# A change to a kernel

A Trainium2 kernel in raw Bass. Each change is traced through the code before it is run; then its result is given, and at the end why.

## The inputs

The reference program's inputs, by name, type and shape:

~~~text
x: float32 [2, 512, 256]
ctx_1024: float32 [2, 1024, 256]
mask_BxS2_if0: int32 [2, 1024]
g_xattn: float32 [4]
g_ffn: float32 [4]
L0_xattn_Wk: float32 [256, 256]
L0_xattn_bk: float32 [256]
L0_xattn_Wv: float32 [256, 256]
L0_xattn_bv: float32 [256]
L0_xattn_Wq: float32 [256, 256]
L0_xattn_bq: float32 [256]
L0_xattn_Woff: float32 [80, 256]
L0_xattn_boff: float32 [80]
L0_xattn_Wo: float32 [256, 256]
L0_xattn_bo: float32 [256]
L0_ffn_rhs: float32 [256, 256]
L1_xattn_Wq: float32 [16, 256, 8]
L1_xattn_Wk: float32 [16, 256, 8]
L1_xattn_Wv: float32 [16, 256, 8]
L1_xattn_Wo: float32 [128, 256]
L1_ffn_Wg: float32 [256, 8]
L1_ffn_bg: float32 [8]
L1_ffn_W1: float32 [8, 256, 1024]
L1_ffn_W2: float32 [8, 1024, 256]
L2_xattn_Wq: float32 [256, 256]
L2_xattn_bq: float32 [256]
L2_xattn_Wk: float32 [256, 256]
L2_xattn_bk: float32 [256]
L2_xattn_Wv: float32 [256, 256]
L2_xattn_bv: float32 [256]
L2_xattn_Wo: float32 [256, 256]
L2_xattn_bo: float32 [256]
L2_ffn_w1_w: float32 [1024, 256]
L2_ffn_w1_s: float32 [1024]
L2_ffn_w2_w: float32 [1024, 256]
L2_ffn_w2_s: float32 [1024]
L2_ffn_h1_w: float32 [1024, 1024]
L2_ffn_h1_s: float32 [1024]
L2_ffn_h2_w: float32 [1024, 1024]
L2_ffn_h2_s: float32 [1024]
L2_ffn_w3_w: float32 [256, 1024]
L2_ffn_w3_s: float32 [256]
L3_xattn_Wq: float32 [256, 32]
L3_xattn_bq: float32 [32]
L3_xattn_Wk: float32 [256, 32]
L3_xattn_bk: float32 [32]
L3_xattn_Wv: float32 [256, 32]
L3_xattn_bv: float32 [32]
L3_xattn_Wo: float32 [32, 256]
L3_xattn_bo: float32 [256]
L3_ffn_W_r: float32 [256, 256]
L3_ffn_W_k: float32 [256, 256]
L3_ffn_W_v: float32 [256, 256]
L3_ffn_mu_r: float32 [256]
L3_ffn_mu_k: float32 [256]
~~~

## The kernel

This version passes the check below. Parts that the changes do not touch are left out, as marked.

~~~python
from contextlib import ExitStack
import concourse.bass as bass
from concourse import mybir
F32 = mybir.dt.float32
BF16 = mybir.dt.bfloat16
F32R = mybir.dt.float32r
I32 = mybir.dt.int32
ALU = mybir.AluOpType
ACT = mybir.ActivationFunctionType
AX = mybir.AxisListType
P = 128
D = 256
DC = D // P
B = 2
S = 512
M = 1024
T = B * S
NT = T // P
QT = S // P
CT = B * M
NCT = CT // P
CH = 512
# ... lines 23 to 25 left out
HK = H0 * NK
# ... lines 27 to 30 left out
ROWS = M + S + 8
ATT = {1: (16, 8, 256 ** -0.5), 2: (16, 16, 0.25), 3: (8, 4, 1.0 / float(32.0 ** 0.5))}
HG = 2
KT = M // P
PARTS = 2
# ... lines 36 to 41 stand in the diff
GROUP0 = {l: sum(NGROUPS[i] for i in range(1, l)) for l in range(1, 5)}
EW = {l: ATT[l][0] * ATT[l][1] for l in ATT}
EC = {l: max(1, EW[l] // P) for l in ATT}
PREP0 = {l: sum(EC[i] * CT // CH for i in range(1, l)) for l in range(1, 5)}
QCH0 = {l: sum(EC[i] * T // CH for i in range(1, l)) for l in range(1, 5)}
GEN_STEPS = M // WIN - 1
GEN_LINKS = 10
def keys_and_queries(gi):
# ... lines 50 to 55 stand in the diff
    l = next(l for l in ATT if k < PREP0[l + 1])
    j = k - PREP0[l]
    return l, min(P, EW[l]), j // (CT // CH), j % (CT // CH)
LN_AT = {0: 0, 2: 1, 3: 2, 4: 3, 5: 4, 6: 5, 7: 6}
# ... lines 60 to 69 stand in the diff
WEIGHTS_AT = 4
WEIGHT_SLOTS = (2, 6)
LN_HOLDS = {3: 8, 4: 60, 5: 22, 6: 12, 7: 16}
# ... lines 73 to 78 stand in the diff
LATE_LOADS = 2 + 3 * 2 + 2 * 3
STORE_LAG = 3
PBUFS = 4
KCHUNKS = PREP0[4]
PREP_BANKS = (2, 3, 4, 5)
VW = sum(EW.values())
V0 = {l: sum(EW[i] for i in range(1, l)) for l in ATT}
# ... lines 86 to 97 left out
def schedule(l):
    steps, turns, u, total = [], 0, 0, NGROUPS[l] * HALVES
    batch = NGROUPS[l] // B
    finish = {}
    for b in range(B - 1):
        first = (b + 1) * batch * KT + CTX_SLOT + 3
        for i, step in enumerate([("heads", (b, c)) for c in range(EC[l])] + [("out", (b, i)) for i in range(2)]):
            finish[first + FINISH_EVERY * i] = step
# ... lines 106 to 112 stand in the diff
        turns += 1
    def maxima(upto):
        nonlocal u
        while u < min(upto, total):
            turn("max", u)
# ... lines 118 to 135 stand in the diff
            maxima(LEAD + HG * sl - sl % 2)
            if u == total and LEAD + HG * (sl - 1) >= total:
                for _ in range(TAIL_HOLDS):
                    turn("hold")
            steps.append(("score", g, kt))
            maxima(LEAD + HG * sl)
            if sl % 2 and sl >= VALUES_LAG:
                steps.append(("values", (sl - VALUES_LAG) // KT, (sl - VALUES_LAG) % KT // 2))
# ... lines 144 to 162 stand in the diff
    for i in range(2):
        turn("out", (B - 1, i))
    return steps
E_MOE, F_MOE = 8, 1024
# ... lines 167 to 171 left out
UP_PER_BANK = CH // CAP
MOE_BUFS = 3
F_GLU = 1024
NF = F_GLU // P
GC = F_GLU
UP_FS = GC // (2 * DC * P)
# ... lines 178 to 197 left out
def build(nc, io):
    with ExitStack() as ctx:
        def sb(name, shape, dt=F32):
            return ctx.enter_context(nc.sbuf_tensor(name, shape, dt))
        def sem(name):
            return ctx.enter_context(nc.semaphore(name))
        st_bank = [ctx.enter_context(nc.psum_tensor(f"st_bank{i}", [P, 2, CH], F32)) for i in range(2)]
        bank = [st_bank[i // 2][:, i % 2, :] for i in range(4)]
        bank += [ctx.enter_context(nc.psum_tensor(f"bank{i}", [P, CH], F32))[:, :] for i in range(4, 8)]
        kv_table = nc.dram_tensor("kv_table", [B, ROWS, 2 * D], F32).ap()
        kparts = {l: nc.dram_tensor(f"kparts{l}", [ATT[l][0] * ATT[l][1], PROD, CT], F32).ap() for l in ATT}
        qparts = {l: nc.dram_tensor(f"qparts{l}", [ATT[l][0] * ATT[l][1], PROD, T], F32).ap() for l in ATT}
# ... lines 210 to 212 left out
        xn = sb("xn", [P, NT, D])
        xnT = sb("xnT", [P, DC, T])
        with nc.sbuf_tensor("ctxT", [P, DC, CT], F32) as ctxT:
            pass
        g_x = [sb(f"g_x{i}", [P, DC, T], F32R) for i in range(2)]
        scan_buf = [ctxT[:, i // 2, i % 2 * GC:(i % 2 + 1) * GC] for i in range(GLU_RAW)]
        scan_bits = ctxT[:, 1, GC:2 * GC].bitcast(I32)
        ident = sb("ident", [P, P])
        identb = sb("identb", [P, P], BF16)
        onesf = sb("onesf", [P, P])
        onesb = sb("onesb", [P, P], BF16)
        zero_row = sb("zero_row", [P, D // 2])
        before = sb("before", [P, P], BF16)
# ... lines 226 to 232 stand in the diff
        gf = sb("gf", [P, 4])
        ARENA = 31 * 1024
        with nc.sbuf_tensor("arena", [P, ARENA], F32) as arena:
            pass
        g_a = [[sb(f"g_a{i}{j}", [P, NF, CH], F32R) for j in range(2)] for i in range(2)]
        g_w = [[sb(f"g_w{i}{j}", [P, GC], F32R) for j in range(2)] for i in range(2)]
        g_w3 = [sb(f"g_w3{j}", [P, NF, D], F32R) for j in range(2)]
        GLU_WORDS = 4 * NF * CH + 4 * GC + 2 * NF * D
        arena_rest = sb("arena_rest", [P, ARENA - GLU_WORDS])
        class Region:
            def __init__(self, at=0):
                self.at = at
            def take(self, shape, dt=F32):
                n = 1
                for s in shape:
                    n *= s
                words = n if dt in (F32, F32R, I32) else (n + 1) // 2
                ap = arena[:, self.at:self.at + words]
                self.at += words
                assert self.at <= ARENA, self.at
                if dt != F32:
                    ap = ap.bitcast(dt)
                if len(shape) == 2:
                    ap = ap.rearrange("p (a b) -> p a b", a=shape[0])
                elif len(shape) == 3:
                    ap = ap.rearrange("p (a b c) -> p a b c", a=shape[0], b=shape[1])
                elif len(shape) == 4:
                    ap = ap.rearrange("p (a b c d) -> p a b c d", a=shape[0], b=shape[1], c=shape[2])
                return ap
# ... lines 262 to 272 left out
        chain_dve, chain_act, chain_pool = sem("chain_dve"), sem("chain_act"), sem("chain_pool")
# ... lines 274 to 292 left out
        prep_st = [sem(f"prep_st{i}") for i in range(PBUFS)]
        qp_mm, qp_hi, qp_lo = sem("qp_mm"), sem("qp_hi"), sem("qp_lo")
        qp_st = [sem(f"qp_st{i}") for i in range(2)]
# ... lines 296 to 304 stand in the diff
        lg_mm, lg_exp_in, lg_exp, mask_ready, den_mm, gate_ready = (sem(n) for n in (
            "lg_mm", "lg_exp_in", "lg_exp", "mask_ready", "den_mm", "gate_ready"))
        zero_ready, slots_zeroed = sem("zero_ready"), sem("slots_zeroed")
# ... lines 308 to 324 left out
        var_ready, rstd_ready = sem("var_ready"), sem("rstd_ready")
# ... lines 326 to 361 left out
        assert r3.at <= w0q_at
# ... lines 363 to 365 left out
        a_iref = a_W[:, 6].rearrange("p a j -> p (a j)").bitcast(I32)
        a_ref = a_W[:, 7].rearrange("p a j -> p (a j)")
        a_ipos = a_W[:, 5].rearrange("p a j -> p (a j)")[:, 0:NT * WIN + NT].bitcast(I32)
# ... lines 369 to 383 stand in the diff
        mw1 = [r.take([DC, F_MOE]) for _ in range(MOE_BUFS)]
        mw2 = [r.take([FM, D]) for _ in range(MOE_BUFS)]
        r = Region()
# ... lines 387 to 396 left out
        sums = [r.take([2 * E_MOE]) for _ in range(4)]
# ... lines 398 to 422 left out
        i8wq, i8wT = r.take([DC, D], BF16), r.take([DC, D], BF16)
        i8wr, i8wsc = r.take([DC]), r.take([DC])
        assert r.at <= kv0_at + 4 * 2 * D
# ... lines 426 to 431 stand in the diff
            return bank[QT_BANKS[t // 2]][:, t % 2 * D:(t % 2 + 1) * D]
        block = ctx.enter_context(nc.Block())
# ... lines 434 to 436 left out
            def link(self, ins):
                self.n += 1
                ins.then_inc(self.s, 1)
                self.eng.wait_ge(self.s, self.n)
        def bc(ap, shape):
            return ap.to_broadcast(shape)
        def by_row(prod):
            return prod.rearrange("p j e -> p (j e)").rearrange("p (e j) -> p e j", j=WIN)
        def expert_part(eng, e, part):
            i, half = e % MOE_BUFS, part % 2
            if part < 2:
                eng.dma_start(mw1[i][:, half], io["w1"][e][half * P:(half + 1) * P, :]).then_inc(unit_w[i], 16)
# ... lines 449 to 464 left out
        def _(sp):
            def ld(dst, src, s):
                sp.dma_start(dst, src).then_inc(s, 16)
            def rows(a):
# ... lines 469 to 511 left out
            def general_windows(col, tiles):
                with sp.If(uncovered):
                    if col == 0 and tiles[0] == 0:
                        for n in range(NCT - 4, NCT):
                            sp.wait_ge(table_written[n % 4], 16 * table_dmas(n))
                        for b in range(B):
                            sp.dma_start(kv_table[b, BACK + M:BACK + M + S, :], kv_table[b, BACK:BACK + S, :]).then_inc(table_written[0], 16)
# ... lines 519 to 548 left out
            def load_rows(l, g, dst, src, cols):
                H, dh, _ = ATT[l]
                gi, h0 = GROUP0[l] + g, (g % (H // HG)) * HG
# ... lines 552 to 565 stand in the diff
                    sp.wait_ge(kq_clear, cleared(l, g))
                else:
# ... lines 568 to 582 stand in the diff
                keys_load(l, 0)
            def attention_loads(l):
                ng = NGROUPS[l]
                for g in range(min(KQ_BUFS, ng)):
# ... lines 587 to 643 left out
            for slots in (slot_in, slot_out):
                sp.dma_start(slots.rearrange("(p a) d -> p (a d)", p=P).rearrange("p (k d) -> p k d", d=D // 2),
                             bc(zero_row[:].unsqueeze(1), [P, SLOT_ROWS // P * 2, D // 2])).then_inc(slots_zeroed, 16)
# ... lines 647 to 657 left out
        def _(pool):
# ... lines 659 to 662 left out
            pool.tensor_copy(identb[:], ident[:]).then_inc(consts_ready, 1)
            pool.memset(onesf[:], 1.0).then_inc(consts_ready, 1)
# ... lines 665 to 667 left out
            for l in ATT:
                pool.memset(vaug[l][:].rearrange("p t h e -> p (t h) e")[:, :, ATT[l][1]], 1.0).then_inc(ones_rows, 1)
            def inverse_deviation(stage, batches=range(B)):
                for b in batches:
                    tiles = slice(b * QT, (b + 1) * QT)
                    pool.wait_ge(var_ready, B * stage + b + 1)
                    ch.link(pool.tensor_scalar(rstd[:, tiles], mv[:, tiles, 1], EPS_LN, None, ALU.add))
                    pool.tensor_tensor(rstd[:, tiles], rstd[:, tiles], minus_half[:, tiles], ALU.pow).then_inc(rstd_ready, 1)
            pool.memset(zero_row[:], 0.0).then_inc(zero_ready, 1)
            pool.wait_ge(consts_ready, 5)
# ... lines 678 to 683 stand in the diff
                t = n % NT
                pool.wait_ge(win_ld[n % NWIN], 16 * (n // NWIN + 1))
                if n >= 2:
                    pool.wait_ge(prod_used, n - 1)
                if n < NT:
                    pool.wait_ge(q0_ready, t // 2 + 1)
                    pool.tensor_tensor(a_prod[n % 2], a_win[n % NWIN], bc(a_q0[:, t, :].unsqueeze(1), [P, WIN, D]), ALU.mult).then_inc(prod_ready, 1)
                else:
# ... lines 692 to 727 stand in the diff
                attention(l)
                inverse_deviation(2 * l + 1, [B - 1])
                if l == 2:
                    for h in range(2):
                        for f in range(NF):
# ... lines 733 to 739 stand in the diff
                    pool.wait_ge(slots_ready, 1)
# ... lines 741 to 747 stand in the diff
        @block.scalar
        def _(act):
            ch = Chain(act, chain_act)
            def ln_evac(stage, halves=range(2)):
                for i in (h * DC + c for h in halves for c in range(DC)):
                    c, h = i % 2, i // 2
                    act.wait_ge(xnT_mm, LN_AT[stage] * 4 + i + 1)
                    act.activation(xnT[:, c, h * CH:(h + 1) * CH], bank[i], ACT.Copy).then_inc(xnT_ready, 1)
            def ctx0_evac(b):
                act.wait_ge(prod_ready, 2 * NT - 1)
                for c in range(DC):
                    act.wait_ge(ctxT_mm, b * DC + c + 1)
                    act.activation(xnT[:, c, b * CH:(b + 1) * CH], bank[b * DC + c], ACT.Copy).then_inc(ctxT_ready, 1)
# ... lines 761 to 767 left out
            def kv0_copy(n):
                act.wait_ge(kv0_mm, n + 1)
                act.wait_ge(table_written[n % 4], 16 * table_dmas(n - 4))
                act.activation(a_kv0[n % 4], bank[4 + n % 2], ACT.Copy).then_inc(kv0_ready, 1)
            def tokens0_evac(b):
                for c in range(DC):
                    act.wait_ge(xnT_mm, DC * b + c + 1)
                    act.activation(xnT[:, c, b * CH:(b + 1) * CH], bank[LN0_BANKS[b][c]], ACT.Copy).then_inc(xnT_ready, 1)
            def queries0_evac(b):
                for c in range(DC):
                    act.wait_ge(qT0_mm, DC * b + c + 1)
                    act.activation(a_qT0[:, c, b * CH:(b + 1) * CH], bank[QT0_BANKS[b][c]], ACT.Identity, bias=a_bq0T[:, c:c + 1]).then_inc(qT0_ready, 1)
            def query_rows(b):
                for i in range(b * QT // 2, (b + 1) * QT // 2):
                    act.wait_ge(q0_mm, i + 1)
                    act.activation(a_q0[:, 2 * i:2 * i + 2, :].rearrange("p t d -> p (t d)"), bank[QT_BANKS[i]], ACT.Copy).then_inc(q0_ready, 1)
            def row_weights(t):
# ... lines 785 to 787 left out
                act.activation(a_W[:, t], a_W[:, t], ACT.Relu, scale=-1.0, bias=onesf[:, 0:1]).then_inc(w_ready, 1)
# ... lines 789 to 817 left out
            act.activation(a_sc[:, 0:QT], a_sc[:, 0:QT], ACT.Exp, scale=0.5 * HD0 ** -0.5).then_inc(exp0_ready, 1)
# ... lines 819 to 824 left out
            def store_parts(k):
                l, n, c, q = chunk_of(k)
                parts, rows = a_parts[k % PBUFS][0:n].bitcast(F32), kparts[l][c * P:c * P + n, :, q * CH:(q + 1) * CH]
                act.wait_ge(prepk_lo, k + 1)
                act.dma_start(rows[:, 0:PARTS], parts).then_inc(prep_st[k % PBUFS], 16)
                act.dma_start(rows[:, PARTS], parts[:, 0]).then_inc(prep_st[k % PBUFS], 16)
            def prepare(k):
# ... lines 832 to 837 left out
                src, dst = bank[PREP_BANKS[k % 4]][0:n, :], a_parts[k % PBUFS][0:n, 0]
# ... lines 839 to 847 left out
            for k in range(KCHUNKS):
                prepare(k)
                if k == 5:
                    act.wait_ge(sub0_ready, 2)
                    act.activation(a_sc[:, QT:], a_sc[:, QT:], ACT.Exp, scale=0.5 * HD0 ** -0.5).then_inc(exp0_ready, 1)
# ... lines 853 to 857 left out
            act.wait_ge(ctxn_ready, 2 * NT)
            act.wait_ge(zero_ready, 1)
# ... lines 860 to 867 stand in the diff
            for i in range(DC):
                act.wait_ge(i8_tr, i + 1)
                act.activation(i8wT[:, i, :], bank[i][:, 0:D // 2].bitcast(BF16), ACT.Copy).then_inc(i8_qT, 1)
            act.wait_ge(i8_bc, 1)
            act.activation(i8sc_bc, bank[OUT0_BANKS[0]][:, 0:D], ACT.Copy).then_inc(i8_qT, 1)
            def i8_tokens_evac(b):
                for c in range(DC):
                    act.wait_ge(i8_tr, DC * (b + 1) + c + 1)
                    act.activation(i8xT[:, c, b * CH:(b + 1) * CH], bank[b * DC + c][:, 0:CH // 2].bitcast(BF16), ACT.Copy).then_inc(i8_qT, 1)
            def q_store(l, k, i):
# ... lines 878 to 880 left out
                rows, copies = qparts[l][c * P:c * P + n, :, q * CH:(q + 1) * CH], 1 if i else PARTS
                act.dma_start(rows[:, PARTS:] if i else rows[:, 0:PARTS],
                              bc(qph[k % 2][i][0:n].bitcast(F32).unsqueeze(1), [n, copies, CH])).then_inc(qp_st[k % 2], 16)
# ... lines 884 to 894 left out
            def attention(l):
                H, dh, scale = ATT[l]
# ... lines 897 to 903 left out
                for step in schedule(l):
                    if step[0] == "late tokens":
                        ln_evac(2, [1])
# ... lines 907 to 919 stand in the diff
                        if sl >= PROBS:
                            act.wait_ge(pv_mm, (sl - PROBS) // 2 + 1)
                        act.wait_ge(st_mm, sl + 1)
                        act.activation(prob[sl % PROBS], st_bank[sl % 2][:], ACT.Exp, scale=scale).then_inc(exp_ready, 1)
                        if kt in WEIGHT_SLOTS and g >= WEIGHTS_AT:
                            i = (g - WEIGHTS_AT) * len(WEIGHT_SLOTS) + WEIGHT_SLOTS.index(kt)
# ... lines 926 to 929 left out
                    elif step[0] == "copy":
                        gi = GROUP0[l] + step[1]
                        act.wait_ge(pv_mm, KT // 2 * (gi + 1))
                        if gi >= 2:
                            act.wait_ge(pv_tr, gi // 2)
                        act.activation(pvs[gi % 2], bank[7][:, 0:D], ACT.Copy).then_inc(pv_evac, 1)
                    elif step[0] == "heads":
                        _, (b, c), place = step
                        act.wait_ge(ctxT_mm, CTX_BANKS0[l] + b * EC[l] + c + 1)
                        act.activation(xnT[0:n, c, b * CH:(b + 1) * CH], bank[TURN_BANKS[place % 3]][0:n, :], ACT.Copy).then_inc(ctxT_ready, 1)
# ... lines 940 to 993 left out
            for i in range(B * DC):
                h, c = i // DC, i % DC
                act.wait_ge(rk_mm, i + 1)
                act.activation(kact[:, c, h * CH:(h + 1) * CH], bank[i], ACT.Relu).then_inc(rk_act, 1)
# ... lines 998 to 1001 left out
        def _(pe):
# ... lines 1003 to 1065 left out
            pe.matmul(bank[3][:, 0:B], onesf[:], a_mpart, start=True, stop=True).then_inc(sum_mm, 1)
# ... lines 1067 to 1147 left out
            def query_product(l, j):
# ... lines 1149 to 1151 left out
                for i in range(DC):
                    ins = pe.matmul(bank[j][0:n, :], w[l]["q"][:, i, c * P:c * P + n], xnT[:, i, q * CH:(q + 1) * CH], start=(i == 0), stop=(i == DC - 1))
                ins.then_inc(qp_mm, 1)
            def attention(l):
                H, dh, _ = ATT[l]
# ... lines 1157 to 1160 left out
                        query_product(l, j)
                    hold_clock(QUERY_HOLDS[l], 4)
                else:
# ... lines 1164 to 1170 stand in the diff
                    if kind == "hold":
                        return max_fin, GROUP0[l] + 1
                    if kind == "max":
                        return max_red, GROUP0[l] * HALVES + what + 1
                    if kind == "heads":
# ... lines 1176 to 1183 stand in the diff
                    gi, rows = GROUP0[l] + g, slice(hh * HALF_P, (hh + 1) * HALF_P)
                    if u % HALVES == 0:
                        pe.wait_ge(kq_clear, cleared(l, g))
# ... lines 1187 to 1215 stand in the diff
                    b, h0 = g // (H // HG), (g % (H // HG)) * HG
                    sl = gi * KT + 2 * m
                    pe.wait_ge(exp_ready, sl + 2)
                    if m == 0:
                        pe.wait_ge(pv_evac, gi) if g else pe.wait_ge(pv_done, l)
                    for i in range(2):
                        for hh in range(HG):
                            tiles = prob[(sl + i) % PROBS][:, hh, :].rearrange("p (j a q) -> p a j q", a=2, q=P)
                            for a in range(2):
                                at = (a * HG + hh) * 32
                                ins = pe.matmul(bank[7][at:at + dh + 1, 0:D], vaug[l][:, b * KT + 2 * m + i, h0 + hh, :], tiles[:, a],
                                                start=(m == 0 and i == 0), stop=(m == KT // 2 - 1 and i == 1))
                    ins.then_inc(pv_mm, 1)
                def turn_context(g, place):
                    gi = GROUP0[l] + g
                    pe.wait_ge(pv_evac, gi + 1)
                    pe.wait_ge(*bank_read(place))
                    turned = bank[TURN_BANKS[place % 3]].rearrange("p (t r e) -> p t r e", t=QT, r=2)
# ... lines 1234 to 1236 left out
                    ins.then_inc(pv_tr, 1)
                def turn_heads(which, place):
                    b, c = which
                    pe.wait_ge(norm_ready, (GROUP0[l] + (b + 1) * NGROUPS[l] // B) // 2)
                    pe.wait_ge(*bank_read(place))
# ... lines 1242 to 1244 left out
                def output(which, place):
                    b, i = which
                    pe.wait_ge(ctxT_ready, CTX_BANKS0[l] + (b + 1) * EC[l])
                    pe.wait_ge(*bank_read(place))
                    for j in range(2):
                        t = b * QT + 2 * i + j
                        o = bank[TURN_BANKS[place % 3]][:, j * D:(j + 1) * D]
                        for c in range(EC[l]):
                            ins = pe.matmul(o, xnT[0:n, c, t * P:(t + 1) * P], w[l]["o"][:, c, :], start=(c == 0), stop=(c == EC[l] - 1 and l == 1))
                        if l > 1:
                            ins = pe.matmul(o, onesf[0:1, :], w[l]["bo"][:], start=False, stop=True)
                        ins.then_inc(out_mm, 1)
                if l == 1:
                    pe.wait_ge(prepv_evac, NCT)
# ... lines 1259 to 1266 stand in the diff
                        score(*step[1:])
                    elif step[0] == "values":
                        values(*step[1:])
                    elif step[0] == "context":
                        turn_context(*step[1:])
                    elif step[0] == "tokens":
                        ln_transposes(2 * l + 1, [step[1]])
                    elif step[0] == "late tokens":
                        ln_transposes(2, [1])
                    elif step[0] == "late query":
# ... lines 1277 to 1310 left out
            pe.matmul(bank[5][:, 0:NT * E_MOE], onesf[:], mskd.rearrange("p t e -> p (t e)"), start=True, stop=True).then_inc(den_mm, 1)
# ... lines 1312 to 1374 left out
            pe.matmul(bank[6][0:1, 0:1], onesf[:, 0:1], low_sum, start=True, stop=True).then_inc(sum_mm, 1)
# ... lines 1376 to 1382 left out
            def gated_unit(low_weights):
# ... lines 1384 to 1389 left out
                for n, c in enumerate(GLU_ORDER):
# ... lines 1391 to 1395 left out
                    if c < UP_CHUNKS:
                        pe.wait_ge(tokens_split, (h + 1) * DC)
                        for i in range(UP_FS):
# ... lines 1399 to 1402 left out
                            for j in range(2):
                                for k in range(DC):
                                    at = (j * DC + k) * UP_FS * P + i * P
# ... lines 1406 to 1466 left out
        def _(dve):
# ... lines 1468 to 1480 left out
            def normalise_batch(stage, b):
                dve.wait_ge(var_ready, B * stage + b + 1)
                dve.wait_ge(rstd_ready, B * stage + b + 1)
                for t in range(b * QT, (b + 1) * QT):
                    dve.tensor_scalar(xn[:, t, :], x[:, t, :], mv[:, t, 0:1], rstd[:, t:t + 1], ALU.subtract, ALU.mult).then_inc(xn_ready, 1)
# ... lines 1486 to 1526 left out
            dve.tensor_reduce(a_mpart, a_maskc, AX.X, ALU.add).then_inc(sum_ready, 1)
# ... lines 1528 to 1532 left out
            half = QT * HK
# ... lines 1534 to 1592 left out
                    def link(ins):
                        gen_links[0] += 1
                        ins.then_inc(gen_chain, 1)
                        dve.wait_ge(gen_chain, gen_links[0])
# ... lines 1597 to 1644 left out
            def window_weights(t):
                if t >= 3:
                    dve.wait_ge(prod_ready, NT + t - 2)
                dve.tensor_reduce(a_A[t % 3], tmp_hjk, AX.X, ALU.add).then_inc(attw_ready, 1)
            def turn(n, uncovered):
                if n in (QT + 1, NT + 1):
# ... lines 1651 to 1654 left out
                    dve.tensor_tensor(sc[:, rows_b[b]], sc[:, rows_b[b]], each_sample(a_mx, b), ALU.subtract).then_inc(sub0_ready, 1)
# ... lines 1656 to 1741 left out
            def quantise(b):
# ... lines 1743 to 1751 left out
                for t in range(b * QT, (b + 1) * QT):
                    dve.tensor_scalar(i8xq[:, t], xn[:, t], -127.0, None, ALU.max).then_inc(i8_xq, 1)
            def add_i8(b):
                dve.wait_ge(i8_qT, DC + 1)
                dve.wait_ge(i8_xq, (b + 1) * QT)
                for t in range(b * QT, (b + 1) * QT):
                    dve.wait_ge(out_mm, NT + t - t % 2 + 2)
                    ch.link(dve.scalar_tensor_tensor(xn[:, t, :], out0(t), i8xsc[:, t:t + 1], i8sc_bc, ALU.mult, ALU.mult))
                    dve.scalar_tensor_tensor(x[:, t, :], xn[:, t, :], tgf[:, 0:1], x[:, t, :], ALU.mult, ALU.add).then_inc(x_ready, 1)
# ... lines 1761 to 1771 left out
            def split_queries(l, first, last):
                n = min(P, EW[l])
                for j in range(first, last):
# ... lines 1775 to 1777 left out
                    if l == 1:
                        ins = dve.tensor_tensor(lo, bank[j][0:n], hi.bitcast(F32), ALU.subtract)
                    else:
                        ins = dve.scalar_tensor_tensor(lo, bank[j][0:n], w[l]["bq"][:, j // 2:j // 2 + 1], hi.bitcast(F32), ALU.add, ALU.subtract)
# ... lines 1782 to 1784 left out
            normalise_batch(2, 1)
            def attention(l):
# ... lines 1787 to 1792 stand in the diff
                    g, col, hf = uu // HALVES, uu % HG * QT + uu // (2 * HG) % QT, uu // HG % 2
                    un = GROUP0[l] * HALVES + uu
                    gi = GROUP0[l] + g
                    dve.wait_ge(max_mm, un + 1)
                    if uu % HALVES == 0 and gi >= 2:
                        dve.wait_ge(max_fin, gi - 1)
                    dve.tensor_reduce(mxh[gi % 2][:, col, hf:hf + 1], bank[TURN_BANKS[place % 3]], AX.X, ALU.max).then_inc(max_red, 1)
                    if uu % HALVES == HALVES - 1:
# ... lines 1801 to 1807 stand in the diff
                    dve.wait_ge(pv_tr, gi // 2 + 1)
                    turned = bank[TURN_BANKS[place % 3]].rearrange("p (q h e) -> p q h e", q=QT, h=2 * HG)
                    if gi >= 2:
                        dve.wait_ge(norm_ready, gi // 2)
                    ch.link(dve.reciprocal(rsum, turned[:, :, :, dh]))
                    dst = xn[:, b * QT:(b + 1) * QT, h0 * dh:(h0 + 2 * HG) * dh].rearrange("p q (h e) -> p q h e", h=2 * HG)
                    dve.tensor_tensor(dst, turned[:, :, :, 0:dh], bc(rsum.unsqueeze(3), [P, QT, 2 * HG, dh]), ALU.mult).then_inc(norm_ready, 1)
                for step in schedule(l):
                    if step[0] == "late split":
                        split_queries(1, 1, 2)
                    elif step[0] == "max":
# ... lines 1819 to 1825 stand in the diff
                        t = b * QT + 2 * i
                        dve.wait_ge(out_mm, OUT_AT[2 * l] * NT + t + 2)
                        dve.scalar_tensor_tensor(x[:, t:t + 2, :], bank[TURN_BANKS[place % 3]].rearrange("p (j d) -> p j d", j=2), tgx[:, l:l + 1],
# ... lines 1829 to 1831 left out
                    elif step[0] == "variance":
                        tile_statistics(2 * l + 1, (step[1] + 1) * QT - 1)
                    elif step[0] == "normalise":
# ... lines 1835 to 1843 left out
            dve.tensor_tensor(lgs, lgs, bc(lgm, [P, NT, E_MOE]), ALU.subtract).then_inc(lg_exp_in, 1)
# ... lines 1845 to 1860 left out
            dve.tensor_tensor(onehot_b, lgs, bc(idx2, [P, NT, E_MOE]), ALU.is_equal).then_inc(onehot_ready, 1)
# ... lines 1862 to 1901 left out
            def copy_returned(n, down, yT, turn):
                dve.wait_ge(down, n + 1)
                if n >= 2:
                    dve.wait_ge(turn, n - 1)
                dve.tensor_copy(unit_outT[n % 2], bank[4 + n % 2][:, 0:DC * CAP].rearrange("p (c s) -> p c s", c=DC)).then_inc(yT, 1)
            def copy_out(n, out, turn, y):
                dve.wait_ge(turn, n + 1)
# ... lines 1909 to 1943 left out
            dve.tensor_reduce(low_sum, scan_bits, AX.X, ALU.max).then_inc(sum_ready, 1)
# ... lines 1945 to 1947 left out
            for t in range(NT):
                dve.wait_ge(gathered[t // QT], 16 * QT)
                dve.scalar_tensor_tensor(x[:, t, :], xn[:, t, :], gate_tok[:, t:t + 1], x[:, t, :], ALU.mult, ALU.add).then_inc(x_ready, 1)
# ... lines 1951 to 1977 left out
            def add_glu(h):
                for q in range(QT):
# ... lines 1980 to 1982 left out
                    dve.scalar_tensor_tensor(x[:, t, :], xn[:, t, :], tgf[:, 2:3], x[:, t, :], ALU.mult, ALU.add).then_inc(x_ready, 1)
# ... lines 1984 to 1987 left out
            def gated_unit(low_weights):
# ... lines 1989 to 1995 left out
                for n, c in enumerate(GLU_ORDER):
                    if c < W3_FIRST:
                        for _ in range(UP_FS if c < UP_CHUNKS else 1):
# ... lines 1999 to 2006 left out
                            if layer == 0:
                                dve.tensor_copy(g_a[0][0][:, f, :], g_tmp[a % 2]).then_inc(gated_high, 1)
                            else:
                                split(g_tmp[a % 2], *(v[:, f, :] for v in g_a[layer % 2])).then_inc(act_split, 1)
# ... lines 2011 to 2050 left out
def kernel(**inputs):
# ... lines 2052 to 2056 left out
    heads = lambda m: m.transpose(1, 0, 2).reshape(m.shape[1], -1)
# ... lines 2058 to 2090 left out
~~~

## The check

Each version is built for the chip and then run in the instruction-level simulator with its race detector on. The run must end, and the outputs must be finite and agree with the reference within bounds. A version can fail by a data race, a semaphore race, a deadlock, NaN or inf, wrong values, a read of memory that it has not written, or a refusal by the build. The simulator fills memory that was never written with NaN and refuses most reads of bytes that still belong to an earlier tile. The race detector takes semaphore waits and drains, with what follows from them, as order. Queue order serves between TensorE's matmuls and transposes, except in the row-tile case below; on another engine it does not order a compute instruction's write after an earlier compute instruction's read, whatever the distance. It also counts as data races, when nothing orders them, two engines on one PSUM bank and 32-partition quadrant, reads included; two matmuls from different row tiles of one tiling mode into one bank and quadrant; and two Pool instructions in which different Q7 cores both read or both write the same 16 partitions, the cores being counted from each operand's start partition. A wait on an engine's compute instruction covers its earlier compute instructions. Most reads of SBUF or PSUM bytes last written under another tensor's name are refused, padding included.

## Change 1, to the kernel above

~~~diff
--- before.py
+++ after.py
@@ -36,6 +36,8 @@
 PROD = 3
 HALF_P = P // HG
 SHIFT_ROWS = 2
+SQ = 32
+SHIFT_DMAS = P // SQ * SHIFT_ROWS
 KQ_BUFS = 4
 PROBS = 6
 NGROUPS = {l: B * ATT[l][0] // HG for l in ATT}
@@ -50,6 +52,8 @@
     return 16 * 2 * HG * (gi // KQ_BUFS + 1)
 def cleared(l, g):
     return GROUP0[l] + l + g + 1
+def contexts_read(l, g):
+    return (GROUP0[l] + g) // 2 + 1 - (l - 1)
 def chunk_rows(k):
     return chunk_of(k)[1]
 def chunk_of(k):
@@ -60,10 +64,8 @@
 OUT_AT = {0: 0, 1: 1, 2: 2, 4: 3, 5: 4, 6: 5}
 CTX_BANKS0 = {0: 0, 1: 2 * DC, 2: 2 * DC + 2 * EC[1], 3: 2 * DC + 2 * EC[1] + 2 * EC[2]}
 HALVES = HG * QT * 2
-LEAD = HALVES + 14
+LEAD = HALVES + 8
 VALUES_LAG = 3
-TURN_LAG = 3
-NORMAL_AFTER = 2
 TAIL_HOLDS = 2
 TURN_BANKS = (4, 5, 6)
 NORMAL_LAG = 4
@@ -73,6 +75,7 @@
 QUERY_HOLDS = {1: 16, 2: 20, 3: 22}
 CTX_HOLD, UNIT_HOLD, MIX_HOLD = 14, 44, 22
 COPY_SLOT = 1
+CLEAR_SLOT = 1
 CTX_SLOT = 4
 FINISH_EVERY = 2
 XN0 = {s: s * NT for s in range(8)}
@@ -106,7 +109,6 @@
         last = first + FINISH_EVERY * (EC[l] + 2)
         finish[last] = ("variance", b)
         finish[last + NORMAL_LAG] = ("normalise", b)
-    later = []
     def turn(kind, *what):
         nonlocal turns
         steps.append((kind, *what, turns))
@@ -118,18 +120,11 @@
             u += 1
             if l == 1 and u in (TOKENS_AT_MAX, QUERY_AT_MAX, SPLIT_AT_MAX):
                 steps.append((("late tokens", "late query", "late split")[(TOKENS_AT_MAX, QUERY_AT_MAX, SPLIT_AT_MAX).index(u)],))
-            if later and later[0][0] <= u:
-                steps.append(later.pop(0)[1])
-            if u > HALVES and u % HALVES == TURN_LAG:
-                turn("turn", u // HALVES - 1)
-            if u == total:
-                turn("turn", NGROUPS[l] - 1)
+            if u % HALVES == 0:
+                steps.append(("shift", u // HALVES - 1))
     def context(g):
         turn("context", g)
-        later.append((u + NORMAL_AFTER, ("normal", *steps[-1][1:])))
-    def normal_now():
-        while later:
-            steps.append(later.pop(0)[1])
+        steps.append(("normal", *steps[-1][1:]))
     for g in range(NGROUPS[l]):
         for kt in range(KT):
             sl = g * KT + kt
@@ -144,19 +139,13 @@
             if kt == COPY_SLOT and g:
                 steps.append(("copy", g - 1))
             if kt == CTX_SLOT and g and g % 2 == 0:
-                if u == total:
-                    normal_now()
                 context(g - 1)
-                if u == total:
-                    normal_now()
             if sl in finish and finish[sl][0] in ("heads", "out"):
-                normal_now()
                 turn(*finish[sl])
             elif sl in finish:
                 steps.append(finish[sl])
     steps += [("values", NGROUPS[l] - 1, m) for m in range((KT - VALUES_LAG + 1) // 2, KT // 2)] + [("copy", NGROUPS[l] - 1)]
     context(NGROUPS[l] - 1)
-    normal_now()
     steps.append(("tokens", 0))
     for c in range(EC[l]):
         turn("heads", (B - 1, c))
@@ -226,7 +215,7 @@
         bnst = sb("bnst", [P, NT, 6])
         mv = sb("mv", [P, NT, 2])
         rstd = sb("rstd", [P, NT])
-        minus_half = sb("minus_half", [P, NT])
+        minus_half, minus_one = sb("minus_half", [P, NT]), sb("minus_one", [P, 1])
         tgx = sb("tgx", [P, 4])
         tgf = sb("tgf", [P, 4])
         gx = sb("gx", [P, 4])
@@ -296,9 +285,9 @@
         kq_clear = sem("kq_clear")
         kq_ld, shift_ld = ([sem(f"{n}{i}") for i in range(KQ_BUFS)] for n in ("kq_ld", "shift_ld"))
         ones_rows = sem("ones_rows")
-        max_mm, max_red, max_fin, max_tr, max_neg, max_lo = (sem(n) for n in ("max_mm", "max_red", "max_fin", "max_tr", "max_neg", "max_lo"))
+        max_mm, max_red, max_fin, max_tr, max_lo = (sem(n) for n in ("max_mm", "max_red", "max_fin", "max_tr", "max_lo"))
         st_mm, exp_ready, pv_mm, pv_done = sem("st_mm"), sem("exp_ready"), sem("pv_mm"), sem("pv_done")
-        pv_evac, pv_tr, norm_ready = sem("pv_evac"), sem("pv_tr"), sem("norm_ready")
+        pv_evac, pv_tr, ctx_read, norm_ready = sem("pv_evac"), sem("pv_tr"), sem("ctx_read"), sem("norm_ready")
         i8_tr, i8_bc, i8_qT, i8_w = sem("i8_tr"), sem("i8_bc"), sem("i8_qT"), sem("i8_w")
         i8_wq, i8_xq = sem("i8_wq"), sem("i8_xq")
         moe_small = sem("moe_small")
@@ -369,15 +358,16 @@
         flag_i = sb("flag_i", [1, 2], I32)
         low_flags = sb("low_flags", [1, 2], I32)
         Kc = [g_x[0][:, 0, :]] + [g_a[0][0][:, 2 * i:2 * i + 2, :].rearrange("p a b -> p (a b)") for i in range(KQ_BUFS - 1)]
-        Qc = [g_a[0][0][:, 2 * (KQ_BUFS - 1):, :]] + [g_a[0][1][:, HG * i:HG * (i + 1), :] for i in range(KQ_BUFS - 1)]
+        Qc = [g_a[0][0][:, 2 * (KQ_BUFS - 1), :]] + [g_a[0][1][:, HG * i, :] for i in range(KQ_BUFS - 1)]
         r = Region(NF * CH + (KQ_BUFS - 1) * HG * CH)
         prob = [r.take([HG, S]) for _ in range(PROBS)]
         mxh = [r.take([HG * QT, 2]) for _ in range(2)]
-        mxg = [r.take([HG * QT]) for _ in range(2)]
-        shn = [r.take([P]) for _ in range(2)]
-        shp = [[r.take([P], F32R) for _ in range(SHIFT_ROWS)] for _ in range(2)]
+        mxg = [r.take([SQ]) for _ in range(2)]
+        mxt = [r.take([SQ]) for _ in range(2)]
+        shp = [[r.take([SQ], F32R) for _ in range(SHIFT_ROWS)] for _ in range(2)]
+        ctx_sums = [r.take([QT * 2 * HG * (max(dh for _, dh, _ in ATT.values()) + 1)]) for _ in range(2)]
         pvs = [xnT[:, 1, CH + i * D:CH + (i + 1) * D] for i in range(2)]
-        rsum = r.take([QT, 2 * HG])
+        rsum, rsum_p = r.take([QT, 2 * HG]), r.take([QT, 2 * HG])
         qph = [[r.take([CH], F32R) for _ in range(PARTS)] for _ in range(2)]
         after_att = r.at
         r = Region(after_att)
@@ -426,6 +416,9 @@
         i8xq, i8xT = r.take([NT, D], BF16), r.take([DC, T], BF16)
         i8xr, i8xsc, i8sc_bc = r.take([NT]), r.take([NT]), r.take([D])
         assert r.at <= kv0_at + 4 * 2 * D + NT * D
+        def context_sums(l, n):
+            dh = ATT[l][1]
+            return ctx_sums[n % 2][:, 0:QT * 2 * HG * (dh + 1)].rearrange("p (q h e) -> p q h e", q=QT, h=2 * HG)
         def out0(t):
             return bank[OUT0_BANKS[t // QT] + t % QT // 2][:, t % 2 * D:(t % 2 + 1) * D]
         def q0_bank(t):
@@ -552,14 +545,14 @@
                 for i in range(HG):
                     head = src[(h0 + i) * dh:(h0 + i + 1) * dh, :, cols].rearrange("d c t -> (d c) t")
                     at = i * HALF_P + SHIFT_ROWS
-                    sp.dma_start(dst[i][at:at + PROD * dh].bitcast(F32), head).then_inc(kq_ld[gi % KQ_BUFS], 16)
+                    sp.dma_start(dst[at:at + PROD * dh].bitcast(F32), head).then_inc(kq_ld[gi % KQ_BUFS], 16)
             def keys_load(l, g):
                 gi, b = GROUP0[l] + g, g // (ATT[l][0] // HG)
                 if g < KQ_BUFS:
                     sp.wait_ge(kq_clear, cleared(l, g) if g else cleared(l, 0) - 1)
                 else:
                     sp.wait_ge(st_mm, KT * (gi - KQ_BUFS + 1))
-                load_rows(l, g, [Kc[gi % KQ_BUFS]] * HG, kparts[l], slice(b * M, (b + 1) * M))
+                load_rows(l, g, Kc[gi % KQ_BUFS], kparts[l], slice(b * M, (b + 1) * M))
             def queries_load(l, g):
                 gi, b = GROUP0[l] + g, g // (ATT[l][0] // HG)
                 if g < KQ_BUFS:
@@ -568,15 +561,14 @@
                     sp.wait_ge(st_mm, KT * (gi - KQ_BUFS + 1))
                 k = QCH0[l] + g % (ATT[l][0] // HG) * HG * ATT[l][1] // P * 2 + b
                 sp.wait_ge(qp_st[k % 2], 16 * PARTS * (k // 2 + 1))
-                load_rows(l, g, [Qc[gi % KQ_BUFS][:, i] for i in range(HG)], qparts[l], slice(b * S, (b + 1) * S))
+                load_rows(l, g, Qc[gi % KQ_BUFS], qparts[l], slice(b * S, (b + 1) * S))
             def shift_load(l, g):
                 gi = GROUP0[l] + g
                 sp.wait_ge(max_lo, gi + 1)
-                for h in range(HG):
+                for r in range(P // SQ):
                     for i in range(SHIFT_ROWS):
-                        row = h * HALF_P + i
-                        sp.dma_start(Qc[gi % KQ_BUFS][row:row + 1, h].bitcast(F32).rearrange("o (q n) -> o q n", n=P),
-                                     shp[gi % 2][i][h * QT:(h + 1) * QT, :].bitcast(F32)).then_inc(shift_ld[gi % KQ_BUFS], 16)
+                        sp.dma_start(Qc[gi % KQ_BUFS][i:i + HALF_P + 1:HALF_P].bitcast(F32).rearrange("h (q r n) -> h q r n", q=QT, n=SQ)[:, :, r],
+                                     shp[gi % 2][i][r * SQ:r * SQ + HG * QT].bitcast(F32)).then_inc(shift_ld[gi % KQ_BUFS], 16)
             def first_keys_load(l):
                 for i in range(PBUFS):
                     sp.wait_ge(prep_st[i], 16 * PARTS * (PREP0[l + 1] // PBUFS))
@@ -678,6 +670,7 @@
             ch.link(pool.memset(onesb[:], 1.0))
             pool.affine_select(out=before[:], in_=onesb[:], compare_op=ALU.is_gt, fill=0.0, base=0,
                                pattern=[[1, P]], channel_multiplier=-1).then_inc(consts_ready, 1)
+            pool.memset(minus_one[:], -1.0)
             ch.link(pool.memset(minus_half[:], -0.5))
             inverse_deviation(0)
             for n in range(2 * NT):
@@ -692,36 +685,52 @@
                     pool.wait_ge(attw_ready, t + 1)
                     pool.tensor_tensor(by_row(a_prod[n % 2]).rearrange("p (h d) j -> p j h d", h=H0), a_win[n % NWIN].rearrange("p j (h d) -> p j h d", h=H0),
                                        bc(a_A[t % 3].rearrange("p h j -> p j h").unsqueeze(3), [P, WIN, H0, HD0]), ALU.mult).then_inc(prod_ready, 1)
-            def shift_rows(l, g):
+            def shift_rows(l, g, shifts, contexts):
                 gi = GROUP0[l] + g
+                pool.wait_ge(max_lo, shifts)
+                if contexts:
+                    pool.wait_ge(norm_ready, contexts)
                 pool.wait_ge(st_mm, KT * (gi - KQ_BUFS + 1))
                 for h in range(HG):
-                    ins = pool.memset(Qc[gi % KQ_BUFS][h * HALF_P:h * HALF_P + SHIFT_ROWS, h].bitcast(F32), 0.0)
+                    ins = pool.memset(Qc[gi % KQ_BUFS][h * HALF_P:h * HALF_P + SHIFT_ROWS].bitcast(F32), 0.0)
                 ins.then_inc(kq_clear, 1)
                 pool.wait_ge(kq_clear, cleared(l, g))
-            def keys_ones(l, g):
-                return pool.memset(Kc[(GROUP0[l] + g) % KQ_BUFS].bitcast(F32), 1.0)
+            def keys_minus_ones(l, g):
+                return pool.memset(Kc[(GROUP0[l] + g) % KQ_BUFS].bitcast(F32), -1.0)
             def attention(l):
+                shifts, contexts = GROUP0[l], 0
                 if l > 1:
                     pool.wait_ge(x_ready, 2 * l * NT)
                     for g in range(min(KQ_BUFS, NGROUPS[l])):
                         if g:
-                            keys_ones(l, g)
+                            keys_minus_ones(l, g)
                         pool.memset(Qc[(GROUP0[l] + g) % KQ_BUFS].bitcast(F32), 0.0).then_inc(kq_clear, 1)
                 for step in schedule(l):
-                    if step[0] == "turn":
+                    if step[0] == "shift":
                         gi = GROUP0[l] + step[1]
-                        pool.wait_ge(max_neg, gi + 1)
-                        ch.link(pool.tensor_copy(shp[gi % 2][0][0:HG * QT, :], shn[gi % 2][0:HG * QT, :]))
-                        pool.tensor_tensor(shp[gi % 2][1][0:HG * QT, :], shn[gi % 2][0:HG * QT, :], shp[gi % 2][0][0:HG * QT, :].bitcast(F32),
-                                           ALU.subtract).then_inc(max_lo, 1)
-                        if KQ_BUFS <= step[1] + 3 < NGROUPS[l]:
-                            shift_rows(l, step[1] + 3)
+                        pool.wait_ge(max_tr, gi + 1)
+                        if gi >= 2:
+                            pool.wait_ge(shift_ld[(gi - 2) % KQ_BUFS], 16 * SHIFT_DMAS * ((gi - 2) // KQ_BUFS + 1))
+                        ch.link(pool.tensor_copy(shp[gi % 2][0], mxt[gi % 2]))
+                        shifts = gi + 1
+                        pool.tensor_tensor(shp[gi % 2][1], mxt[gi % 2], shp[gi % 2][0].bitcast(F32), ALU.subtract).then_inc(max_lo, 1)
+                    elif step[0] == "score" and step[2] == CLEAR_SLOT and KQ_BUFS <= step[1] + 3 < NGROUPS[l]:
+                        shift_rows(l, step[1] + 3, shifts, contexts)
+                    elif step[0] == "normal" and step[1] < NGROUPS[l] - 1:
+                        _, g, _ = step
+                        n, dh = (GROUP0[l] + g) // 2, ATT[l][1]
+                        b, h0 = g // (ATT[l][0] // HG), (g % (ATT[l][0] // HG) - 1) * HG
+                        pool.wait_ge(ctx_read, contexts_read(l, g))
+                        dst = xn[:, b * QT:(b + 1) * QT, h0 * dh:(h0 + 2 * HG) * dh].rearrange("p q (h e) -> p q h e", h=2 * HG)
+                        sums = context_sums(l, n)
+                        contexts = n + 1
+                        ch.link(pool.tensor_tensor(rsum_p, sums[:, :, :, dh], bc(minus_one[:, 0:1].unsqueeze(2), [P, QT, 2 * HG]), ALU.pow))
+                        pool.tensor_tensor(dst, sums[:, :, :, 0:dh], bc(rsum_p.unsqueeze(3), [P, QT, 2 * HG, dh]), ALU.mult).then_inc(norm_ready, 1)
                     elif step[0] == "variance":
                         inverse_deviation(2 * l + 1, [step[1]])
             pool.wait_ge(prepk_mm, KCHUNKS)
             pool.wait_ge(prepv_mm, NCT)
-            keys_ones(1, 0).then_inc(kq_clear, 1)
+            keys_minus_ones(1, 0).then_inc(kq_clear, 1)
             inverse_deviation(1)
             for l in ATT:
                 inverse_deviation(2 * l)
@@ -733,7 +742,7 @@
                             pool.wait_ge(gated_high, h * NF + f + 1)
                             pool.tensor_tensor(g_a[0][1][:, f, :], g_tmp[f % 2], g_a[0][0][:, f, :].bitcast(F32), ALU.subtract).then_inc(act_split, 1)
                     pool.wait_ge(glu_mm, BLOCKS + NF)
-                    keys_ones(3, 0).then_inc(kq_clear, 1)
+                    keys_minus_ones(3, 0).then_inc(kq_clear, 1)
                 if l == 1:
                     pool.wait_ge(slots_zeroed, 32)
                     pool.wait_ge(xn_ready, XN0[3] + NT)
@@ -741,7 +750,7 @@
                     for t in range(NT):
                         pool.indirect_dma_start(slot_in, bass.IndirectOffsetOnAxis(slot_i[:, t:t + 1], 0), xn[:, t, :], None).then_inc(scattered, 16)
                     pool.wait_ge(scan_done, GLU_CHUNKS)
-                    keys_ones(2, 0).then_inc(kq_clear, 1)
+                    keys_minus_ones(2, 0).then_inc(kq_clear, 1)
                     pool.wait_ge(units_done, 1)
                     for t in range(NT):
                         pool.indirect_dma_start(xn[:, t, :], None, slot_out, bass.IndirectOffsetOnAxis(slot_i[:, t:t + 1], 0)).then_inc(gathered[t // QT], 16)
@@ -860,8 +869,8 @@
             act.wait_ge(kq_clear, 1)
             for g in range(KQ_BUFS):
                 if g:
-                    act.activation(Kc[g], bc(onesf[:, 0:1], [P, M]), ACT.Copy)
-                act.activation(Qc[g], bc(zero_row[:, 0:1].unsqueeze(2), [P, HG, CH]), ACT.Copy).then_inc(kq_clear, 1)
+                    act.activation(Kc[g], bc(onesf[:, 0:1], [P, M]), ACT.Copy, scale=-1.0)
+                act.activation(Qc[g], bc(zero_row[:, 0:1], [P, CH]), ACT.Copy).then_inc(kq_clear, 1)
                 if g == 1:
                     ctx0_evac(1)
             act.wait_ge(i8_wq, 1)
@@ -907,13 +916,14 @@
                     elif step[0] == "late query":
                         query_part(1, 1)
                         q_store(1, 1, 1)
-                    elif step[0] == "turn":
+                    elif step[0] == "normal" and step[1] < NGROUPS[l] - 1:
                         _, g, place = step
-                        gi = GROUP0[l] + g
-                        act.wait_ge(max_tr, gi + 1)
-                        if gi >= 2:
-                            act.wait_ge(shift_ld[(gi - 2) % KQ_BUFS], 16 * HG * SHIFT_ROWS * ((gi - 2) // KQ_BUFS + 1))
-                        act.activation(shn[gi % 2][0:HG * QT, :], bank[TURN_BANKS[place % 3]][0:HG * QT, 0:P], ACT.Copy, scale=-1.0).then_inc(max_neg, 1)
+                        k = (GROUP0[l] + g) // 2
+                        act.wait_ge(pv_tr, k + 1)
+                        if k >= 2:
+                            act.wait_ge(norm_ready, k - 1)
+                        turned = bank[TURN_BANKS[place % 3]].rearrange("p (q h e) -> p q h e", q=QT, h=2 * HG)
+                        act.activation(context_sums(l, k), turned[:, :, :, 0:dh + 1], ACT.Copy).then_inc(ctx_read, 1)
                     elif step[0] == "score":
                         _, g, kt = step
                         sl = (GROUP0[l] + g) * KT + kt
@@ -1164,7 +1174,7 @@
                     hold_clock(QUERY_HOLDS[l], 1)
                     pe.wait_ge(x_ready, stage * NT)
                 order = schedule(l)
-                rotation = [step for step in order if step[0] in ("max", "turn", "context", "heads", "out", "hold")]
+                rotation = [step for step in order if step[0] in ("max", "context", "heads", "out", "hold")]
                 def bank_read(place):
                     step = rotation[place - len(TURN_BANKS)]
                     kind, what = step[0], step[1]
@@ -1176,8 +1186,8 @@
                         return ctxT_ready, CTX_BANKS0[l] + what[0] * EC[l] + what[1] + 1
                     if kind == "out":
                         return x_ready, stage * NT + what[0] * QT + what[1] * 2 + 2
-                    if kind == "turn":
-                        return max_neg, GROUP0[l] + what + 1
+                    if what < NGROUPS[l] - 1:
+                        return ctx_read, contexts_read(l, what)
                     return norm_ready, (GROUP0[l] + what) // 2 + 1
                 def row_max(u, place):
                     g, hh, qt, half = u // HALVES, u % HG, u // (2 * HG) % QT, u // HG % 2
@@ -1187,29 +1197,24 @@
                         pe.wait_ge(kq_ld[gi % KQ_BUFS], keys_and_queries(gi))
                     if place >= len(TURN_BANKS):
                         pe.wait_ge(*bank_read(place))
-                    pe.matmul(bank[TURN_BANKS[place % 3]], Qc[gi % KQ_BUFS][rows, hh, qt * P:(qt + 1) * P], Kc[gi % KQ_BUFS][rows, half * CH:(half + 1) * CH],
+                    pe.matmul(bank[TURN_BANKS[place % 3]], Qc[gi % KQ_BUFS][rows, qt * P:(qt + 1) * P], Kc[gi % KQ_BUFS][rows, half * CH:(half + 1) * CH],
                               start=True, stop=True).then_inc(max_mm, 1)
                 def hold_bank(place):
                     pe.wait_ge(*bank_read(place))
                     rows = slice(place % 3 % HG * HALF_P, (place % 3 % HG + 1) * HALF_P)
                     pe.matmul(bank[TURN_BANKS[place % 3]], identb[rows], bc(identb[rows].unsqueeze(1), [HALF_P, CH // P, P]), start=True, stop=True)
-                def turn_max(g, place):
-                    gi = GROUP0[l] + g
-                    pe.wait_ge(max_fin, gi + 1)
-                    pe.wait_ge(*bank_read(place))
-                    pe.transpose(bank[TURN_BANKS[place % 3]][0:HG * QT, 0:P], mxg[gi % 2], ident[:]).then_inc(max_tr, 1)
                 def score(g, kt):
                     gi = GROUP0[l] + g
                     sl = gi * KT + kt
                     if sl == GROUP0[l] * KT:
                         pe.wait_ge(qp_lo, QCH0[l + 1])
                     if kt == 0:
-                        pe.wait_ge(shift_ld[gi % KQ_BUFS], 16 * HG * SHIFT_ROWS * (gi // KQ_BUFS + 1))
+                        pe.wait_ge(shift_ld[gi % KQ_BUFS], 16 * SHIFT_DMAS * (gi // KQ_BUFS + 1))
                     if sl >= 2:
                         pe.wait_ge(exp_ready, sl - 1)
                     for hh in range(HG):
                         rows = slice(hh * HALF_P, (hh + 1) * HALF_P)
-                        ins = pe.matmul(st_bank[sl % 2][:, hh, :], Kc[gi % KQ_BUFS][rows, kt * P:(kt + 1) * P], Qc[gi % KQ_BUFS][rows, hh, :], start=True, stop=True)
+                        ins = pe.matmul(st_bank[sl % 2][:, hh, :], Kc[gi % KQ_BUFS][rows, kt * P:(kt + 1) * P], Qc[gi % KQ_BUFS][rows, :], start=True, stop=True)
                     ins.then_inc(st_mm, 1)
                 def values(g, m):
                     gi = GROUP0[l] + g
@@ -1259,8 +1264,6 @@
                 for step in order:
                     if step[0] == "max":
                         row_max(*step[1:])
-                    elif step[0] == "turn":
-                        turn_max(*step[1:])
                     elif step[0] == "hold":
                         hold_bank(*step[1:])
                     elif step[0] == "score":
@@ -1787,6 +1790,9 @@
                 H, dh, _ = ATT[l]
                 n = min(P, EW[l])
                 dve.memset(bank[7], 0.0).then_inc(pv_done, 1)
+                for i in range(2):
+                    ins = dve.memset(mxg[i][:, HG * QT:], 0.0)
+                ch.link(ins)
                 if l > 1:
                     split_queries(l, 0, 2)
                 def reduce_half(uu, place):
@@ -1801,7 +1807,13 @@
                         dve.wait_ge(max_red, un + 1)
                         if gi >= 2:
                             dve.wait_ge(max_tr, gi - 1)
-                        dve.tensor_reduce(mxg[gi % 2], mxh[gi % 2], AX.X, ALU.max).then_inc(max_fin, 1)
+                        dve.tensor_reduce(mxg[gi % 2][:, 0:HG * QT], mxh[gi % 2], AX.X, ALU.max).then_inc(max_fin, 1)
+                def turn_max(g):
+                    gi = GROUP0[l] + g
+                    dve.wait_ge(max_fin, gi + 1)
+                    if gi >= 2:
+                        dve.wait_ge(max_lo, gi - 1)
+                    dve.transpose(mxt[gi % 2], mxg[gi % 2]).then_inc(max_tr, 1)
                 def normalise_context(g, place):
                     gi = GROUP0[l] + g
                     b, h0 = g // (H // HG), (g % (H // HG) - 1) * HG
@@ -1819,7 +1831,9 @@
                         if step[1] == 8 and l > 1:
                             split_queries(l, 2, QCH0[l + 1] - QCH0[l])
                         reduce_half(*step[1:])
-                    elif step[0] == "normal":
+                    elif step[0] == "shift":
+                        turn_max(step[1])
+                    elif step[0] == "normal" and step[1] == NGROUPS[l] - 1:
                         normalise_context(*step[1:])
                     elif step[0] == "out":
                         _, (b, i), place = step
~~~

### Trace

1. Hunks in order.
- `SQ = 32`, `SHIFT_DMAS = 128//32*2 = 8`; `contexts_read` counts on the new semaphore `ctx_read`.
- `LEAD` goes from 30 to 24 (`HALVES = 16`); `TURN_LAG`, `NORMAL_AFTER` and `later` go; `CLEAR_SLOT = 1`.
- `schedule`: "shift" replaces "turn" and takes no bank place; "normal" follows "context" at once.
- New `minus_one` [128,1]; `max_neg` goes.
- `Qc` becomes [128, 512]; `mxg`, `mxt`, `shp` become [128, 32]; new `ctx_sums`, `rsum_p`.
- SP: `load_rows` takes one `dst`; `shift_load` issues 8 DMAs on `shift_ld`.
- Pool: keys filled with -1; "shift" splits `mxt`; `shift_rows` moves to score slot 1; "normal" writes `xn`.
- ACT: layer 1 fills; "normal" copies a turn bank into `ctx_sums`.
- PE: `turn_max` goes; `bank_read` returns `ctx_read`.
- DVE: memset of `mxg` padding, `dve.transpose`, "normal" for the last group only.

2. Numbers. `NGROUPS` = 16, 16, 8 and `GROUP0` = 0, 16, 32. Before slot `sl` scores, `u` = 24 + 2·sl − sl%2; after it, 24 + 2·sl. Shift(0) comes at u = 16, before slot 0. Shift(j), u = 16(j+1), comes at sl = 8j − 4, kt = 4 of group j−1, before that score: shift(1) at sl 4, shift(15) at sl 116. Score(j, 0) at sl 8j waits on `shift_ld`, so the shift is four slots ahead.

3. Shift layout. `mxg[p, h*4+qt]` after the 32×32 block transpose gives `mxt[r*32 + c, k] = mxg[r*32 + k, c]`. The source `shp[..][r*32 : r*32+8]` is [8, 32]. The destination is partitions i and i+64, view `(q r n)`, column q·128 + r·32 + n, order (h, q, n): 2·4·32 = 256 elements on both sides. Query token r·32+k of tile q lands in its own column. Key rows hold −1 and the shift rows +max, so the score is qk − max as before. Unused key rows of −1 meet zero query rows. In `row_max` the shift rows are zero. Values agree.

4. `shift_ld` count: 8 DMAs × 16 = 128 per use; PE and Pool both wait `16 * SHIFT_DMAS * (…//4 + 1)`. Full multiples only. The next use of slot gi%4 is issued after `max_lo >= gi+5`, which follows Pool's wait at gi+2 on this count. PE's score(gi,0) precedes max matmuls of group gi+4 in PE's queue, which feed that `max_lo`. Both waits come ahead of later increments.

5. `mxg`, `mxt`, `shp`. Padding columns 8:32 are set by the memset and `ch.link(ins)`, so the transpose reads no unwritten byte. At layers 2 and 3 the memset follows the previous layer's transposes; DVE's `dve.wait_ge(pv_tr, …)` in the last `normalise_context` lies behind score → `shift_ld` → `max_lo` → `max_tr`. The `mxg` rewrite waits `max_tr >= gi-1`; the `mxt` rewrite waits `max_lo >= gi-1`; the `shp` rewrite waits `shift_ld` of gi−2. `shp[0]` to `shp[1]` is linked. All four edges are closed by printed waits.

6. Does ACT's copy share a bank with another engine? It waits `pv_tr >= k+1` and reads bank `4 + place%3`. PE's next use of that bank, place+3, waits `ctx_read >= contexts_read`. ACT increments for g = 1, 3, …, 13: 7 in layer 1. `contexts_read(1,1) = 1`, `(1,13) = 7`, `(2,1) = 17//2+1−1 = 8`, `(2,13) = 14`, `(3,1) = 33//2+1−2 = 15`, `(3,5) = 17`. The counts match. DVE reads other banks meanwhile. `ctx_sums` holds 16·17 = 272 words; layer 1 uses 144.

7. `ctx_sums` reuse. ACT at k waits `norm_ready >= k-1`. For k = 2 that is Pool's context 0, the last reader of `ctx_sums[0]`. For k = 9 (layer 2) the last reader of slot 1 was k = 5; `>= 8` covers it.

8. `norm_ready` now has two writers: Pool for k = 0..6, DVE for k = 7. DVE's increment follows `dve.wait_ge(norm_ready, gi // 2)` = 7, so it is the eighth. Pool's k = 8 increment follows `pool.wait_ge(x_ready, 2*l*NT)`, which counts DVE instructions later than k = 7. The same holds at 16 and 20. The order of increments is fixed, and `turn_heads` waits 4 and 8 as before.

9. `rsum_p` is written by Pool at k+1 after Pool's multiply read it at k. Is that write ordered? Context(1) is at sl 20, context(3) at sl 36. Between them, score steps with kt = 1 at sl 25 and 33 call `shift_rows(l, 6)` and `(l, 7)`, each with `pool.wait_ge(norm_ready, contexts)`, contexts = 1. Last trip of layer 1: context(11), k = 5, at sl 100; context(13), k = 6, at sl 116. Slots 105 and 113 have g+3 = 16, 17, not below 16, so no `shift_rows` runs. ACT at k = 6 waits only `norm_ready >= 5`, which is k = 4.

10. Other routes for k = 5 → 6. At sl 100 the order is shift(13), context(11). At sl 108 shift(14) runs `ch.link(pool.tensor_copy(...))`: a wait on a later Pool instruction, which covers the earlier multiply. That link closes it. Layer 3: context(1) sl 20, (3) sl 36, (5) sl 52; shift(6) at sl 44 links between the last two. The `rsum_p` suspicion closes.

11. Pool core rule. The moved memsets cover partitions 0:2 and 64:66. Counted from each operand's start partition, core 0 writes partitions 64–65 of `Qc`. Full-width Pool writes (`shp`, `rsum_p`, `xn`) write those 16 partitions from core 4. Before: `pool.wait_ge(max_lo, shifts)` covers the last shift pair and `norm_ready >= contexts` the last normal pair. At the first call (sl 9, g = 4) shifts = 2 and contexts = 0, with no normal yet. After: `pool.wait_ge(kq_clear, cleared(l, g))`. A "variance" step's unlinked `pow` into `rstd` is also full width. Layer 1: first = 8·8+4+3 = 71, last = 71 + 3·`FINISH_EVERY` 2 = 77, kt = 5. The next `shift_rows` is at sl 81. Shift(10) fell at sl 76, before the variance step; shift(11) falls at sl 84. Context(9) is at sl 84, context(7) at sl 68.

12. So between `pool.tensor_tensor(rstd…, ALU.pow).then_inc(rstd_ready, 1)` at sl 77 and the memsets at sl 81, Pool waits `max_lo >= 11` (sl 76), `norm_ready >= 4` (sl 68) and `st_mm >= 8*(13−4+1) = 80`, score 79. Does score 79 follow the `pow`? DVE waits `rstd_ready` only at "normalise", sl 77 + 4 = 81, placed after that slot's score. PE's waits through score 79 are `exp_ready`, `bank_read`, `shift_ld`, `kq_clear`, none reaching `rstd_ready`. The `pow` writes partitions 64–79 from core 4, and the second memset writes 64–65 from core 0, unordered. The old code had a `ch.link` just before `shift_rows`; the move dropped it. The Trainium skill, "GPSIMD Engine Reference", warns that consecutive Pool instructions are no barrier between cores.

13. Remaining. `minus_one` is covered by the next link. Deadlock: `kq_clear` for group 4 comes at sl 9 after score 7; its first max is u index 64, sl 20. No cycle shows. Pool operands are all SBUF, and `pow` on Pool is in use. The call sites of `shift_load` are left out.

14. Weighing. The one open pair is step 12: no wait orders it on any schedule, in layer 1, and the check's Pool rule counts two cores writing the same 16 partitions. The doubt is whether that rule spans different tensors and a write-only memset. A data race is forecast; otherwise a pass.

Verdict before the run: it fails with a data race (chance of passing: 36 in 100).

### Result

The version failed with a data race.

~~~text
RaceCondition: Serialization hazard (Pool instruction with Q7 core 4 writing SBUF partitions 64-79 then Pool instruction with Q7 core 0 writing SBUF partitions 64-79): the earlier instruction is Pool instruction #99 and engine Pool is only synchronized with Pool instructions through #98 when the current instruction issues; two Q7 cores both reading, or both writing, the same 16 SBUF partitions at the same time can corrupt data and hang the Pool engine (seen on trn2 hardware). Make the Pool engine wait for the earlier instruction's completion before it issues the current one.
Earlier instruction:
I-1677 :  PL TensorTensor wait:S[chain_pool]>=26 out=[dt.float32@rstd_set:[[8, 128], [1, 4]]] in=[dt.float32@rstd_set:[[8, 128], [1, 4]], dt.float32@minus_half_set:[[8, 128], [1, 4]]] op=AluOpType.pow  update:S[rstd_ready]++1
Current instruction:
I-1682 :  PL Memset out=[dt.float32@g_a01_set+262144:[[4096, 2], [1, 512]]] mode=Const constant=0  update:S[kq_clear]++1
~~~

## Trying a fix

Step 12 found it: instruction #99 is the `pow` into `rstd` from core 4, and the current memset writes partitions 64-65 of `g_a01` from core 0, with Pool synchronized only through #98. A repair can supply a Pool wait on that `rstd_ready` increment; the "variance" branch covers layer 2 too.

~~~diff
--- before.py
+++ after.py
@@ -729,4 +729,5 @@
                     elif step[0] == "variance":
                         inverse_deviation(2 * l + 1, [step[1]])
+                        pool.wait_ge(rstd_ready, B * (2 * l + 1) + step[1] + 1)
             pool.wait_ge(prepk_mm, KCHUNKS)
             pool.wait_ge(prepv_mm, NCT)
~~~

Each `pow` adds one to `rstd_ready` in stage and batch order, so stage 3, batch 0 gives 7, the same count that `normalise_batch` uses. Pool then passes the wait only after `pow` is complete, before any later memset. No other engine has to act after the `pow`, so no deadlock arises, and later increments come after the wait. What remains is a second fault in the new `ctx_sums`, `xn` or transpose paths that this stop hid. Chance of passing: 75 in 100.

The patched version passed the check.

The pass confirms that a Pool wait on the `pow` closes the reported pair, and no further fault showed; the patched version was not run on a chip. The patch cures the fault with real order. It gives up Pool going on to its next step while the `pow` runs. In layer 3 that wait is more than needed: the variance step falls at slot 45, after the last `shift_rows` at slot 33. No run tested layer 2's pair alone.

## Why change 1 failed

The check's rule decides the case: two Pool instructions whose different Q7 cores write the same 16 partitions need a wait or an explicit drain between them, even when they write different tensors. In the original kernel `shift_rows` ran just after the "turn" step's `ch.link`, whose wait on a later Pool instruction also covered any earlier `pow`. The message reports possible corruption and hangs on trn2 hardware.

The trace in hindsight. Steps 11 and 12 decided it, and their slots and wait values recount correctly. Step 12's list of PE's waits through score 79 is incomplete: in layer 1's `attention` it omits `x_ready` and `prepv_evac` before the loop, `xn_ready` in the "late tokens" step, `xnT_ready` in the "late query" step, `qp_lo` in `score`, `kq_ld` in `row_max`, `pv_evac` and `pv_done` in `values`, `pv_evac` in `turn_context`, `norm_ready` in `turn_heads` and `ctxT_ready` in `output`. None of these follows the `pow`, so its conclusion stands. Step 13 is false in "u index 64, sl 20": the indices issued by the end of slot 20 reach 63, and index 64 comes at slot 21. Step 14's "The one open pair" misses layer 2, where the variance step at slot 79 meets `shift_rows` at slot 81 the same way. The failing run settled step 14's doubt: the rule spans different tensors and a write-only memset. Step 13's deadlock check left the call sites of `shift_load` open; the patched version ran to its end.

To carry over. When a Pool instruction moves to another point of the schedule, list the Pool instructions that can now come before or after it and in which a different Q7 core writes the same 16 partitions that it writes, or reads the same 16 that it reads, on any tensor. Count the cores from each operand's start partition. For each such pair, find a wait that covers the earlier instruction's completion, or an explicit drain, before the later one issues.
